# A change to a kernel

A Trainium2 kernel in raw Bass. Each change is traced through the code before it is run; then its result is given, and at the end why.

## The kernel

This version passes the check below. Parts that the changes do not touch are left out, as marked.

~~~python
import concourse.bass as bass
from concourse import mybir
from contextlib import ExitStack
F32 = mybir.dt.float32
F32R = mybir.dt.float32r
I32 = mybir.dt.int32
ALU = mybir.AluOpType
ACT = mybir.ActivationFunctionType
AX_X = mybir.AxisListType.X
PE, DVE, ACTE = mybir.EngineType.PE, mybir.EngineType.DVE, mybir.EngineType.Activation
P = 128
class Steps:
    def __init__(self, eng, sem):
        self.eng, self.sem, self.n = eng, sem, 0
    def then(self, ins):
        ins.then_inc(self.sem, 1)
        self.n += 1
        self.eng.wait_ge(self.sem, self.n)
def macaron_kernel(nc, x_in, w_q12, w_k12, w_v, lq1, lk1, lq2, lk2, Wr, br, W1, b1, W2, b2, gamma, beta, out):
    BATCHES, S, D = x_in.shape
    E, F, _ = W1.shape
    TB = S // P
    NT = BATCHES * TB
    N = BATCHES * S
    FC = F // P
    PAIRS = 2 * TB
    GB = BATCHES // 2
    GN = GB * S
    REGION = GN + P
    ROW = D + 1
    GSLOTS = 2 * GN // P + E - 1
    SLOTS = 2 * GSLOTS
    RING = 8
    EPS = 1e-5
    SCALE = float(D) ** -0.25
# ... lines 36 to 42 stand in the diff
    ctx = ExitStack()
    with ctx:
        def sb(name, cols, dt=F32, parts=P):
            return ctx.enter_context(nc.sbuf_tensor(name, [parts, cols], dt))
        def sem(name):
            return ctx.enter_context(nc.semaphore(name))
        banks = ctx.enter_context(nc.psum_tensor("banks", [P, 8 * 512], F32))
        def bank(i, a=0, b=512):
# ... lines 51 to 60 stand in the diff
        wr = tgt[0:E, 0:D]
        b1r = tgt[0:E * FC, 6 * D:7 * D]
        Mh, Ml = sb("Mh", 2 * D, F32R), sb("Ml", 2 * D, F32R)
        wv = sb("wv", D)
        ident, ones, upper = sb("ident", P), sb("ones", P), sb("upper", P)
# ... lines 66 to 70 left out
        rowbuf = sb("rowbuf", 2 * TB * 2 * ROW)
        dest = sb("dest", NT * 2, I32)
        G = E * TB
        lg, eq, oh1, oh2, cnt, pos = (sb(n, G) for n in ("lg", "eq", "oh1", "oh2", "cnt", "pos"))
        run = lg
        first, segm = sb("first", G), sb("segm", G)
        m1, m2, kk, ex, den = (sb(n, TB) for n in ("m1", "m2", "kk", "ex", "den"))
        wts = sb("wts", NT * 2)
        slotf, slot = sb("slotf", BATCHES * 2 * TB), sb("slot", BATCHES * 2 * TB, I32)
        carry, base = sb("carry", E), sb("base", E)
        carry_i = sb("carry_i", 2 * E, I32)
        GT = GN // P
        tile128 = sb("tile128", GT)
# ... lines 84 to 97 stand in the diff
        scratch = sb("scratch", 5 * S + 2 * TB * QG * P)
        p1 = [scratch[:, i * S:(i + 1) * S] for i in range(3)]
        p2 = [scratch[:, (3 + i) * S:(4 + i) * S] for i in range(2)]
        dT = [scratch[:, 5 * S + g * TB * QG * P:5 * S + (g + 1) * TB * QG * P] for g in range(2)]
        at = [0]
# ... lines 103 to 109 stand in the diff
        zb = sb("zb", PAIRS * D)
        zat = [0]
        def lent_z(n):
            zat[0] += n
            return zb[0:1, zat[0] - n:zat[0]]
        cmp1, after, found = zb[:, 0:E * GT], lent(PAIRS * E), lent(PAIRS)
        zat[0] = E * GT
        cmp2 = lent_z(GSLOTS * E)
        assert at[0] <= 5 * S
        eidf, offf, roff = lent_z(GSLOTS), lent_z(GSLOTS), lent_z(GSLOTS)
        free = 5 * S
        zs = [zb, scratch[:, free:free + PAIRS * D], scratch[:, free + PAIRS * D:free + 2 * PAIRS * D], scratch[:, 0:PAIRS * D]]
        free += 2 * PAIRS * D
        sums = [sum_r] + [scratch[:, free + i * TB * D:free + (i + 1) * TB * D] for i in range(BATCHES - 1)]
        nb = sb("nb", 2 * TB)
        l1, l2 = sb("l1", TB), sb("l2", TB)
# ... lines 126 to 150 stand in the diff
        went_by = sem("went_by")
        z_loaded = [sem(f"z_loaded{h}") for h in range(2)]
        y_sent = [sem(f"y_sent{r}") for r in range(RING)]
        y_written = [sem(f"y_written{r}") for r in range(RING)]
        x_v = x_in.rearrange("b (p j) d -> b p (j d)", p=P)
        out_v = out.rearrange("b (p j) d -> b p (j d)", p=P)
        results_v = results.rearrange("(b p j) d -> b p (j d)", p=P, b=BATCHES)
        row_places = [t.rearrange("p (j k r) -> p j k r", j=TB, k=2)
# ... lines 159 to 173 stand in the diff
        xt_v = xt.rearrange("p (r c) -> p r c", r=RING)
        def by_expert(t):
            return t[:, :].rearrange("p (e t) -> p e t", e=E)
        def by_tile(t):
            return t[:, :].rearrange("p (e t) -> p t e", e=E)
        def over_experts(t):
# ... lines 180 to 188 stand in the diff
            return 16 * -(-(T - r) // RING)
        def y_gone(T):
            r = T % RING
            return (y_written[r], sent(T, r)) if T - RING < SLOTS else (y_sent[r], sent(T, r) - sent(SLOTS, r))
        N_SMALL = 10
        GROUPS = TB // QG
# ... lines 195 to 202 left out
        LAST_AT = GSLOTS + 6
        def wait_apart(eng, *waits):
            for sem, v in waits:
                eng.wait_ge(sem, v)
            eng.sem_inc(went_by, 1)
        block = ctx.enter_context(nc.Block())
        @block.sync
        def _(sp):
            for b in range(BATCHES):
                sp.dma_start(x[:, b * TB * D:(b + 1) * TB * D], x_v[b]).then_inc(x_loaded[b], 16)
            sp.dma_start(raw1.rearrange("f (g d) -> f g d", d=D), W1.rearrange("e (c f) d -> f (e c) d", f=P)).then_inc(w_loaded, 16)
            sp.dma_start(raw2.rearrange("d (e f) -> d e f", e=E), W2.rearrange("e d f -> d e f")).then_inc(w_loaded, 16)
            sp.dma_start(qkw[:, 0:2 * D], w_q12).then_inc(small_loaded, 16)
            sp.dma_start(qkw[:, 2 * D:4 * D], w_k12).then_inc(small_loaded, 16)
            sp.dma_start(wv[:, :], w_v).then_inc(small_loaded, 16)
            for i, l in enumerate((lq1, lk1, lq2, lk2)):
# ... lines 219 to 225 stand in the diff
            def pad(g, e):
                at = sp.value_load(carry_i[0:1, g * E + e:g * E + e + 1], min_val=0, max_val=E * REGION)
                sp.dma_start(rows[g][bass.ds(at, P), :], padrows[:, :]).then_inc(pads_sent, 16)
            def group_ready(p, g):
                sp.wait_ge(table_ready, 2 * p + g + 1)
                sp.wait_ge(pads_sent, 16 * (2 + E * (2 * p + g + 1)))
                for par in range(2):
                    sp.wait_ge(rows_sent[par], 16 * PAIRS * (2 * p + g + 1))
            def load(p, s):
                T, g = SLOTS * p + s, s // GSLOTS
                r = T % RING
                at = sp.value_load(row_of[0:1, s:s + 1], min_val=0, max_val=E * REGION)
                if T >= RING:
                    wait_apart(sp, (xT_ps, T - RING + 1))
                if T >= RING and p:
                    wait_apart(sp, y_gone(T))
                sp.dma_start(xt[:, r * ROW:(r + 1) * ROW], rows[g][bass.ds(at, P), :]).then_inc(xt_loaded[r], 16)
            def write_y(s):
                r = s % RING
                wait_apart(sp, (y_sb, s + 1))
                sp.dma_start(yrows[s // GSLOTS][s % GSLOTS * P:(s % GSLOTS + 1) * P, :], ys[:, r * D:(r + 1) * D]).then_inc(y_written[r], 16)
            def all_sent(g):
                for r in range(RING):
                    sp.wait_ge(y_sent[r], sent(SLOTS + GSLOTS * (g + 1), r) - sent(SLOTS, r))
            def pads(p, g):
                sp.wait_ge(counts_ready, 2 * p + g + 1)
# ... lines 252 to 255 left out
            sp.wait_ge(wT_ps, 2 * E)
            for s in range(SLOTS):
# ... lines 258 to 264 left out
            for s in range(SLOTS - Y_BEHIND, SLOTS):
# ... lines 266 to 268 left out
            sp.wait_ge(dT_ps, TB * BATCHES)
            for s in range(SLOTS):
                if s == 30:
                    sp.wait_ge(counts_ready, 4)
# ... lines 273 to 277 left out
                if s == GSLOTS + 10:
                    all_sent(0)
                    for b in range(GB):
                        sp.dma_start(zs[b][:, :], results_v[b]).then_inc(zs_loaded[b], 16)
            all_sent(1)
            for b in range(GB, BATCHES):
                sp.dma_start(zs[b][:, :], results_v[b]).then_inc(zs_loaded[b], 16)
            for b in range(BATCHES):
                sp.wait_ge(x_done, b + 1)
                sp.dma_start(out_v[b], x[:, b * TB * D:(b + 1) * TB * D]).then_inc(stored, 16)
            sp.wait_ge(stored, 16 * BATCHES)
        @block.gpsimd
        def _(pool):
            steps = Steps(pool, pool_step)
            pool.memset(ident[:, :], 0.0)
# ... lines 293 to 298 left out
            pool.iota(dest[:, :], [[2 * S, BATCHES], [2, TB], [1, 2]], base=0, channel_multiplier=2 * TB)
            pool.iota(base[:, :], [[REGION, E]], base=0, channel_multiplier=0, allow_small_or_imprecise_dtypes=True)
            pool.iota(first[:, :], [[-1, E], [0, TB]], base=E, channel_multiplier=0, allow_small_or_imprecise_dtypes=True)
            pool.iota(tile128[:, :], [[P, GT]], base=0, channel_multiplier=0, allow_small_or_imprecise_dtypes=True)
            steps.then(pool.iota(sidx[:, :], [[1, GSLOTS]], base=0, channel_multiplier=0, allow_small_or_imprecise_dtypes=True))
            pool.affine_select(out=ident[:, :], in_=ident[:, :], compare_op=ALU.not_equal, fill=1.0, base=0,
# ... lines 305 to 307 left out
            pool.iota(padrows[:, D:ROW].bitcast(I32), [[0, 1]], base=2 * N, channel_multiplier=1)
            steps.then(pool.affine_select(out=by_expert(segm), in_=by_expert(segm), compare_op=ALU.not_equal, fill=0.0, base=0,
                                          pattern=[[0, E], [1, TB]], channel_multiplier=0))
            pool.nop().then_inc(masks_made, 1)
            def rstd(n):
# ... lines 313 to 316 left out
                pool.tensor_scalar(nm[n % LN], nm[n % LN], -1.0, 0.0, ALU.mult, ALU.add).then_inc(ln_rstd, 1)
            def add_beta(p, b):
                pool.wait_ge(rows_ready, BATCHES * p + b + 1)
                xb = x[:, b * TB * D:(b + 1) * TB * D].rearrange("p (j d) -> p j d", j=TB)
                pool.tensor_tensor(xb, xb, betab[:, :].unsqueeze(1).broadcast_to([P, TB, D]), ALU.add).then_inc(beta_added, 1)
            def scatter(p, b, pieces=range(2 * TB)):
                if pieces[0] == 0:
                    wait_apart(pool, (slots_ready, BATCHES * p + b + 1), (rows_copied, BATCHES * p + b + 1))
# ... lines 325 to 328 left out
            def gather(b, pieces):
                for i in pieces:
# ... lines 331 to 333 left out
                    if i % TB == 0 and b:
                        wait_apart(pool, (z_used, 2 * b + i // TB - 1))
                    pool.indirect_dma_start(zb[:, i * D:(i + 1) * D], None, yrows[b // GB],
                                            bass.IndirectOffsetOnAxis(slot[:, b * PAIRS + i:b * PAIRS + i + 1], 0)).then_inc(z_loaded[i // TB], 16)
# ... lines 338 to 340 left out
            def send(s):
                T = SLOTS + s
                r = T % RING
                wait_apart(pool, (y_sb, T + 1))
# ... lines 345 to 347 left out
            def value_scale(b, g):
# ... lines 349 to 352 left out
                pool.tensor_tensor(so[:, part], so[:, part], r1[:, part], ALU.mult).then_inc(so_ready, 1)
            def merge_add(b):
                pool.wait_ge(scaled, b)
                rb = sum_r[:, :].rearrange("p (j d) -> p j d", j=TB)
                steps.then(pool.tensor_tensor(rb, rb, gammab[:, :].unsqueeze(1).broadcast_to([P, TB, D]), ALU.mult))
                pool.wait_ge(beta_added, b + 1)
                xb = x[:, b * TB * D:(b + 1) * TB * D]
                pool.tensor_tensor(xb, xb, sum_r[:, :], ALU.add).then_inc(merged, 1)
            def add_tokens(b):
                pool.wait_ge(weighted, b + 1)
                pool.tensor_tensor(sums[b][:, :], sums[b][:, :], tgt[:, b * TB * D:(b + 1) * TB * D], ALU.add).then_inc(token_added, 1)
            def gain(b):
                pool.wait_ge(scaled, BATCHES + b)
                rb = sums[b][:, :].rearrange("p (j d) -> p j d", j=TB)
                pool.tensor_tensor(rb, rb, gammab[:, :].unsqueeze(1).broadcast_to([P, TB, D]), ALU.mult).then_inc(gained, 1)
# ... lines 368 to 371 left out
            for s in range(SLOTS):
                wait_apart(pool, (y_sb, s + 1))
# ... lines 374 to 407 left out
            assert n == 4 * BATCHES - 1
            for s in range(SLOTS):
# ... lines 410 to 431 left out
        @block.scalar
        def _(act):
            act.dma_start(wr[:, :], Wr).then_inc(router_loaded, 16)
            act.dma_start(b1r, b1.rearrange("e (c f) -> (e c) f", f=P)).then_inc(router_loaded, 16)
            act.dma_start(brb[:, :], br.partition_broadcast(P)).then_inc(router_loaded, 16)
# ... lines 437 to 445 stand in the diff
                    ins = act.activation(dst(j), src[:, j * D:(j + 1) * D], ACT.Identity, scale=rs[n % LN][:, j:j + 1], bias=nm[n % LN][:, j:j + 1])
                return ins
            def make_rows(p, b, n, tiles=range(TB)):
                if p:
# ... lines 450 to 453 left out
            def make_xn(b, n, tiles=range(TB)):
                ins = normalise(lambda j: xn[b % 2][:, j * D:(j + 1) * D], x[:, b * TB * D:(b + 1) * TB * D], n, tiles)
                if tiles[-1] == TB - 1:
                    ins.then_inc(xn_ready, 1)
            def copy_rows(p, b):
                act.wait_ge(rows_ready, BATCHES * p + b + 1)
                rb = rows_of(p, b)[:, :, 0, 0:D]
                act.activation(rows_of(p, b)[:, :, 1, 0:D], rb, ACT.Copy)
                act.activation(tgt[:, b * TB * D:(b + 1) * TB * D].rearrange("p (j d) -> p j d", j=TB), rb, ACT.Copy).then_inc(rows_copied, 1)
            def copy_tgtT(a, i):
                act.wait_ge(tgtT_ps, 2 * a + i + 1)
                act.activation(tgtT[:, i * 512:(i + 1) * 512], bank(rows_bank(a)), ACT.Copy).then_inc(tgtT_sb, 1)
# ... lines 466 to 498 stand in the diff
            def copy_xm(b):
                for m in range(4):
                    act.wait_ge(xm_ps, 4 * b + m + 1)
                    act.activation(xmh[:, m * 512:(m + 1) * 512], bank(m), ACT.Copy).then_inc(xmh_sb, 1)
            def dT_copy(b, i):
                act.wait_ge(dT_ps, TB * b + i + 1)
                if b and i % QG == 0:
                    act.wait_ge(oT_ps, GROUPS * (b - 1) + i // QG + 1)
                act.activation(dT[i // QG].rearrange("p (k q) -> p k q", k=TB)[:, :, (i % QG) * P:(i % QG + 1) * P],
                               banks[:, 4 * 512:6 * 512].rearrange("p (k q) -> p k q", k=TB), ACT.Copy).then_inc(dT_sb, 1)
            def o_copy(b, g):
                act.wait_ge(oT_ps, GROUPS * b + g + 1)
                act.activation(oT[g], bank(6), ACT.Copy).then_inc(oT_sb, 1)
            def squares(b, g):
                act.wait_ge(o_ps, GROUPS * b + g + 1)
                for q in range(QG):
                    i = g * QG + q
                    ins = act.activation(oT[g][:, q * D:(q + 1) * D], bank(o_bank(b, g), q * P, (q + 1) * P), ACT.Square,
                                         scale=r1[:, i:i + 1], accum_out=ss[:, i:i + 1])
                ins.then_inc(ss_ready, 1)
            def attention(b, n):
                def probabilities(i):
                    t = TB * b + i
                    for m, (pp, ll) in enumerate(((p1[t % 3], l1), (p2[t % 2], l2))):
                        act.wait_ge(nb_ready, 2 * t + m + 1)
                        if m == 0 and t >= 3:
                            act.wait_ge(dT_ps, t - 2)
                        if m == 1 and t >= 2:
                            act.wait_ge(diff_ready, t - 1)
                        act.activation(pp, banks[:, 2 * m * 512:(2 * m + 2) * 512], ACT.Exp,
                                       bias=nb[:, 2 * i + m:2 * i + m + 1], scale=1.0,
# ... lines 530 to 532 left out
                for i in range(TB):
                    if b == 0 and i == 0:
                        for r in range(RING):
                            act.wait_ge(y_written[r], sent(SLOTS, r))
# ... lines 537 to 566 left out
            def weigh(f, tiles):
                act.wait_ge(zs_loaded[f], 16)
                for j in tiles:
                    c = (f * TB + j) * 2
                    ins = act.activation(sums[f][:, j * D:(j + 1) * D], zs[f][:, 2 * j * D:(2 * j + 1) * D], ACT.Copy, scale=wts[:, c:c + 1])
# ... lines 572 to 582 left out
            act.wait_ge(masks_made, 1)
            act.activation(ss[:, :], nhalf[:, :], ACT.Identity)
            act.wait_ge(wr_ps, 1)
# ... lines 586 to 594 left out
            act.wait_ge(table_ready, 2)
# ... lines 596 to 609 left out
            for s in range(-2, SLOTS):
                step(1, s)
# ... lines 612 to 620 left out
                if s == GSLOTS - 1:
                    act.wait_ge(table_ready, 4)
                for f in range(GB):
# ... lines 624 to 626 left out
                    scale = s - LAST_AT - 18 - 10 * f
                    if 0 <= scale < 2:
                        rescale(f, range(4 * scale, 4 * scale + 4))
# ... lines 630 to 633 left out
        def _(pe):
            def three(o, ah, al, bh, bl):
                pe.matmul(o, ah, bh, start=True, stop=False)
                pe.matmul(o, ah, bl, start=False, stop=False)
                return pe.matmul(o, al, bh, start=False, stop=True)
            def router_weights():
                pe.wait_ge(masks_made, 1)
                pe.wait_ge(router_loaded, 48)
                pe.transpose(bank(4, 0, E), wr[:, :], ident[0:E, 0:E])
                pe.transpose(bank(4, E, E + E * FC), b1r, ident[0:E * FC, 0:E * FC]).then_inc(wr_ps, 1)
            def weights(experts):
                pe.wait_ge(w_loaded, 32)
                for g in experts:
                    if g >= 2:
                        pe.wait_ge(w1_sb, g - 1)
                        pe.wait_ge(w2_sb, g - 1)
                    for c in range(FC):
                        k = g * FC + c
                        ins = pe.transpose(bank(g % 2, c * P, (c + 1) * P), raw1[:, k * D:(k + 1) * D], ident[:, :])
                    ins.then_inc(wT_ps, 1)
                    for c in range(FC):
                        k = g * FC + c
                        ins = pe.transpose(bank(2 + g % 2, c * P, (c + 1) * P), raw2[:, k * P:(k + 1) * P], ident[:, :])
                    ins.then_inc(wT_ps, 1)
            def turn_rows(a, i):
# ... lines 659 to 661 left out
                elif a:
                    pe.wait_ge(tgtT_sb, 2 * a)
                    if rows_bank(a) == 7:
                        pe.wait_ge(slots_ready, a)
                for j in range(4):
                    ins = pe.transpose(bank(rows_bank(a), j * P, (j + 1) * P), rows_of(*divmod(a, BATCHES))[:, 4 * i + j, 0, 0:D], ident[:, :])
                ins.then_inc(tgtT_ps, 1)
            def logits(a):
                pe.wait_ge(tgtT_sb, 2 * a + 2)
                if a:
                    pe.wait_ge(slots_ready, a)
# ... lines 673 to 676 left out
            def prefix(a):
                pe.wait_ge(cnt_ready, a + 1)
                pe.matmul(bank(7, 0, G), upper[:, :], cnt[:, :], start=True, stop=True)
                pe.matmul(bank(7, G, 2 * G), ones[:, :], cnt[:, :], start=True, stop=True).then_inc(prefix_ps, 1)
            def turn_x(T):
# ... lines 682 to 728 stand in the diff
                    pe.wait_ge(dT_sb, TB * b - 2)
                for t in range(TB):
                    ins = pe.transpose(bank(4 + t // 4, (t % 4) * P, (t % 4 + 1) * P), xn[b % 2][:, t * D:(t + 1) * D], ident[:, :])
                ins.then_inc(xnT_ps, 1)
            def multiply_M(b):
                pe.wait_ge(xnTh_sb, b + 1)
                pe.wait_ge(xnTl_sb, b + 1)
                for m in range(4):
# ... lines 737 to 739 left out
                    three(bank(m), Mh[:, c], Ml[:, c], xnTh[:, h], xnTl[:, h]).then_inc(xm_ps, 1)
            def scores(b, i):
                for m in range(2):
                    if i:
                        pe.wait_ge(p_ready, 2 * (TB * b + i) + m - 1)
                    for h in range(2):
                        c, k = slice(m * S + i * P, m * S + (i + 1) * P), slice(h * 512, (h + 1) * 512)
                        ins = three(bank(2 * m + h), xmh[:, c], xml[:, c], xnTh[:, k], xnTl[:, k])
                    ins.then_inc(s_ps, 1)
            def turn(b, i):
# ... lines 750 to 753 left out
                for k in range(TB):
                    ins = pe.transpose(bank(4 + k // 4, (k % 4) * P, (k % 4 + 1) * P), p1[t % 3][:, k * P:(k + 1) * P], ident[:, :])
                ins.then_inc(dT_ps, 1)
            def values(b, g, half):
                if half == 0:
                    pe.wait_ge(dT_sb, TB * b + (g + 1) * QG)
                    if GROUPS * b + g:
                        pe.wait_ge(values_added, GROUPS * b + g)
                for k in range(half * TB // 2, (half + 1) * TB // 2):
                    ins = pe.matmul(bank(6), xn[b % 2][:, k * D:(k + 1) * D], dT[g][:, k * QG * P:(k + 1) * QG * P],
# ... lines 764 to 766 left out
            def multiply_Wv(b, g):
                pe.wait_ge(oT_sb, GROUPS * b + g + 1)
                if o_bank(b, g) == 7:
                    pe.wait_ge(slots_ready, BATCHES + b)
                for q in range(QG):
# ... lines 772 to 807 left out
            pe.wait_ge(router_ready, 1)
            for i in range(2):
                turn_rows(0, i)
            for b in range(BATCHES):
# ... lines 812 to 815 left out
                if b == 1:
                    pe.wait_ge(lam_in, 1)
                    pe.matmul(bank(5, 0, 2), ones[:, :], lamp[:, :], start=True, stop=True).then_inc(lam_ps, 1)
                    pe.wait_ge(small_loaded, 16 * N_SMALL)
                    for m in range(4):
                        ins = pe.transpose(bank(4, m * D, (m + 1) * D), qkw[:, m * D:(m + 1) * D], ident[:, :])
# ... lines 822 to 825 left out
            pe.wait_ge(w1_sb, E)
            pe.wait_ge(w2_sb, E)
            pe.wait_ge(qkT_sb, 1)
            for m in range(2):
                ins = pe.matmul(bank(3, m * D, (m + 1) * D), qkwT[:, m * D:(m + 1) * D], qkwT[:, (2 + m) * D:(3 + m) * D], start=True, stop=True)
            ins.then_inc(M_ps, 1)
            pe.wait_ge(M_sb, 1)
# ... lines 833 to 839 stand in the diff
            for b in range(BATCHES):
                attention(b)
            b, a = BATCHES - 1, 2 * BATCHES - 1
            turn(b, TB - 1)
            for half in range(2):
                values(b, 1, half)
# ... lines 846 to 852 stand in the diff
                    pe.wait_ge(table_ready, 4)
                step(1, s)
                if s == TURN_AT + 3:
                    logits(a)
                if s == CHOOSE_AT + 3:
                    prefix(a)
        @block.vector
        def _(dve):
            steps = Steps(dve, dve_step)
# ... lines 862 to 868 stand in the diff
                dve.wait_ge(small_loaded, 16 * N_SMALL)
                dve.tensor_scalar(gammab[:, :], gammab[:, :], 0.5, None, ALU.mult)
                dve.tensor_scalar(betab[:, :], betab[:, :], 0.5, None, ALU.mult)
                dve.tensor_tensor(lamp[:, 0:1], lamv[:, 0:1], lamv[:, 1:2], ALU.mult)
# ... lines 873 to 881 stand in the diff
                steps.then(dve.tensor_scalar(nlam[:, :], nlam[:, :], -LAMBDA_INIT, None, ALU.add))
            def linked(ins):
                ins.then_inc(dve_step, 1)
                steps.n += 1
                wait_apart(dve, (dve_step, steps.n))
# ... lines 887 to 903 left out
            def read_logits(a):
                dve.wait_ge(logits_ps, a + 1)
                dve.tensor_tensor(by_expert(lg), bank(7, 0, G).rearrange("p (e t) -> p e t", e=E), over_tiles(brb), ALU.add).then_inc(lg_read, 1)
            def choose(a):
                dve.wait_ge(lg_read, a + 1)
                for m, oh in ((m1, oh1), (m2, oh2)):
# ... lines 910 to 912 left out
                    steps.then(dve.tensor_tensor(eq[:, :], eq[:, :], first[:, :], ALU.mult))
# ... lines 914 to 916 left out
                    if oh is oh1:
                        steps.then(dve.scalar_tensor_tensor(lg[:, :], oh1[:, :], -3.0e38, lg[:, :], ALU.mult, ALU.add))
                        yield
                dve.tensor_tensor(cnt[:, :], oh1[:, :], oh2[:, :], ALU.add).then_inc(cnt_ready, 1)
                dve.tensor_tensor(ex[:, :], m2[:, :], m1[:, :], ALU.subtract).then_inc(gap_ready, 1)
                yield
            def place(a, b):
# ... lines 924 to 926 left out
                dve.tensor_copy(rows_of(p, b)[:, :, :, D].bitcast(I32), dest_v[:, b * TB:(b + 1) * TB, :])
                dve.wait_ge(gap_exp, a + 1)
                steps.then(dve.tensor_scalar(den[:, :], ex[:, :], 1.0, None, ALU.add))
# ... lines 930 to 932 left out
                dve.tensor_tensor(w[:, :, 1], ex[:, :], den[:, :], ALU.mult)
                yield
                dve.wait_ge(prefix_ps, a + 1)
                totals = bank(7, G, 2 * G)
                steps.then(dve.tensor_tensor_scan(run[:, :], segm[:, :], totals, 0.0, ALU.mult, ALU.add))
                steps.then(dve.tensor_tensor(pos[:, :], run[:, :], totals, ALU.subtract))
                yield
                steps.then(dve.tensor_tensor(pos[:, :], pos[:, :], bank(7, 0, G), ALU.add))
                steps.then(dve.tensor_tensor(by_expert(pos), by_expert(pos), over_tiles(carry), ALU.add))
                yield
                steps.then(dve.tensor_tensor(carry[:, :], carry[:, :], by_expert(run)[:, :, TB - 1], ALU.add))
                sf = slotf[:, b * PAIRS:(b + 1) * PAIRS]
                sv = sf.rearrange("p (t k) -> p t k", k=2)
                for k, oh in enumerate((oh1, oh2)):
                    steps.then(dve.tensor_tensor(eq[:, :], oh[:, :], pos[:, :], ALU.mult))
                    steps.then(dve.tensor_reduce(sv[:, :, k], by_tile(eq), AX_X, ALU.add))
                    yield
                dve.tensor_copy(slot[:, b * PAIRS:(b + 1) * PAIRS], sf).then_inc(slots_ready, 1)
# ... lines 951 to 958 left out
            def table(g):
                mine = slice(g * GSLOTS, (g + 1) * GSLOTS)
                dve.tensor_copy(carry_i[:, g * E:(g + 1) * E], carry[:, :]).then_inc(counts_ready, 1)
                steps.then(dve.tensor_tensor(carry[:, :], carry[:, :], base[:, :], ALU.subtract))
# ... lines 963 to 966 left out
                steps.then(dve.tensor_reduce(ntile[:, :], c1, AX_X, ALU.add))
                dve.tensor_scalar(shift[:, g * E:(g + 1) * E], ntile[:, :], float(P), float(REGION), ALU.mult, ALU.subtract)
                steps.then(dve.tensor_tensor_scan(tend[:, :], onesE[:, :], ntile[0:1, :], 0.0, ALU.mult, ALU.add))
# ... lines 970 to 973 left out
                steps.then(dve.tensor_reduce(eidf[:, :], c2, AX_X, ALU.add))
                yield
                steps.then(dve.tensor_tensor(c2, c2, ntile[0:1, :].unsqueeze(1).broadcast_to([1, GSLOTS, E]), ALU.mult))
                steps.then(dve.tensor_reduce(offf[:, :], c2, AX_X, ALU.add))
                yield
                steps.then(dve.tensor_tensor(offf[:, :], sidx[:, :], offf[:, :], ALU.subtract))
                steps.then(dve.tensor_scalar(offf[:, :], offf[:, :], float(P), None, ALU.mult))
# ... lines 981 to 988 stand in the diff
                mine = slotf[:, b * PAIRS:(b + 1) * PAIRS]
                past = after.rearrange("p (i e) -> p i e", e=E)[:, :, 1:E]
                steps.then(dve.tensor_tensor(past, mine.unsqueeze(2).broadcast_to([P, PAIRS, E - 1]),
                                             base[:, 1:E].unsqueeze(1).broadcast_to([P, PAIRS, E - 1]), ALU.is_ge))
                yield
                g = b // GB
                steps.then(dve.tensor_tensor(past, past, shift[:, g * E:(g + 1) * E - 1].unsqueeze(1).broadcast_to([P, PAIRS, E - 1]), ALU.mult))
                yield
                steps.then(dve.tensor_reduce(found[:, :], past, AX_X, ALU.add))
                yield
# ... lines 999 to 1034 stand in the diff
            def first_result(b, tiles, z, r):
                for j in tiles:
                    c = (b * TB + j) * D
                    ins = dve.scalar_tensor_tensor(r[:, j * D:(j + 1) * D], z[:, 2 * j * D:(2 * j + 1) * D], w(b, j, 0), tgt[:, c:c + D], ALU.mult, ALU.add)
                return ins
            def second_result(b, tiles, z, r):
                for j in tiles:
                    rj = r[:, j * D:(j + 1) * D]
                    ins = dve.scalar_tensor_tensor(rj, z[:, (2 * j + 1) * D:(2 * j + 2) * D], w(b, j, 1), rj, ALU.mult, ALU.add)
                return ins
            def merge_tiles(b, tiles):
# ... lines 1046 to 1048 left out
                second_result(b, tiles, zb, sum_r).then_inc(z_used, 1)
                dve.wait_ge(z_used, 2 * b + h + 1)
                return tile_stats(st_r, sum_tile, tiles)
            def center(n, r, tiles=range(TB)):
                dve.wait_ge(ln_stats, n + 1)
                for j in tiles:
                    rj = r[:, j * D:(j + 1) * D]
                    ins = dve.scalar_tensor_tensor(rj, rj, mv[n % LN][:, j, 0:1], gammab[:, :], ALU.subtract, ALU.mult)
                steps.then(ins)
            def add_centered(b, n, r, tiles=range(TB)):
                dve.wait_ge(ln_rstd, n + 1)
                for j in tiles:
                    xj = x_tile(b)(j)
                    ins = dve.scalar_tensor_tensor(xj, r[:, j * D:(j + 1) * D], rs[n % LN][:, j:j + 1], xj, ALU.mult, ALU.add)
                return ins
            def first_merge(n):
                pairs = [range(j, j + 2) for j in range(0, TB, 2)]
                for h in range(2):
# ... lines 1067 to 1071 left out
                    for t in half:
                        ins = second_result(0, t, zb, sum_r)
                        if t is half[-1]:
                            ins.then_inc(z_used, 1)
                            dve.wait_ge(z_used, h + 1)
# ... lines 1077 to 1132 left out
            def xnT_rest(b):
                dve.wait_ge(xnTh_sb, b + 1)
                dve.tensor_tensor(xnTl[:, :], banks[:, 4 * 512:6 * 512], xnTh[:, :].bitcast(F32), ALU.subtract).then_inc(xnTl_sb, 1)
            def xm_rest(b):
                for m in range(4):
                    h = slice(m * 512, (m + 1) * 512)
                    dve.wait_ge(xmh_sb, 4 * b + m + 1)
                    dve.tensor_tensor(xml[:, h], bank(m), xmh[:, h].bitcast(F32), ALU.subtract).then_inc(xml_sb, 1)
# ... lines 1141 to 1148 left out
            def attention(b, n):
# ... lines 1150 to 1154 left out
                def difference(i):
# ... lines 1156 to 1162 left out
                    dve.scalar_tensor_tensor(pp, p2[i % 2], cc[:, c], pp, ALU.mult, ALU.add).then_inc(diff_ready, 1)
# ... lines 1164 to 1218 left out
            dve.scalar_tensor_tensor(Ml[:, :], bank(3, 0, 2 * D), SCALE, Mh[:, :].bitcast(F32), ALU.mult, ALU.subtract).then_inc(M_sb, 1)
# ... lines 1220 to 1288 left out
~~~

## The check

Each version is built for the chip and then run in the instruction-level simulator with its race detector on. The run must end, and the outputs must be finite and agree with the reference within bounds. A version can fail by a data race, a semaphore race, a deadlock, NaN or inf, wrong values, a read of memory that it has not written, or a refusal by the build. The simulator fills memory that was never written with NaN and refuses most reads of bytes that still belong to an earlier tile.

## Change 1, to the kernel above

~~~diff
--- before.py
+++ after.py
@@ -36,7 +36,7 @@
     LAMBDA_INIT = 0.8
     OUT_GAIN = (1.0 - LAMBDA_INIT) ** -2
     QG = 4
-    assert D == P and S == TB * P and F % P == 0 and SLOTS % 2 == 0 and TB % QG == 0
+    assert D == P and S == TB * P and F % P == 0 and SLOTS % 2 == 0 and FC % 2 == 0 and TB % QG == 0
     rows = [nc.dram_tensor(f"rows{g}", [E * REGION + P, ROW], F32).ap() for g in range(2)]
     yrows = [nc.dram_tensor(f"yrows{g}", [GSLOTS * P, D], F32).ap() for g in range(2)]
     results = nc.dram_tensor("results", [2 * N, D], F32).ap()
@@ -51,10 +51,9 @@
             return banks[:, i * 512 + a:i * 512 + b]
         x = sb("x", NT * D)
         tgt = sb("tgt", NT * D)
-        w1h, w1l = sb("w1h", E * F, F32R), sb("w1l", E * F, F32R)
-        w2T = sb("w2T", E * FC * D)
-        BIAS = FC + D
-        biases = sb("biases", E * BIAS)
+        W2_AT, B1_AT, B2_AT = F, F + FC * D, F + FC * D + FC
+        BLOCK = B2_AT + D
+        blocks = sb("blocks", E * BLOCK)
         gammab, betab = sb("gammab", D), sb("betab", D)
         brb = sb("brb", E)
         wrT = sb("wrT", E)
@@ -84,14 +83,12 @@
         ntile, tend, onesE = sb("ntile", E), sb("tend", E, parts=1), sb("onesE", E, parts=1)
         shift = sb("shift", 2 * E)
         sidx = sb("sidx", GSLOTS, parts=1)
-        weights_at = sb("weights_at", SLOTS, I32, parts=1)
-        biases_at = sb("biases_at", SLOTS, I32, parts=1)
+        block_at = sb("block_at", SLOTS, I32, parts=1)
         row_of = sb("row_of", SLOTS, I32, parts=1)
         padrows = sb("padrows", ROW)
         xn = [sb(f"xn{i}", TB * D) for i in range(2)]
         sum_r = sb("sum_r", TB * D)
         xnTh, xnTl = sb("xnTh", S, F32R), sb("xnTl", S, F32R)
-        xh, xl = xnTh[:, 0:2 * P], xnTl[:, 0:2 * P]
         tgtT = sum_r
         xmh, xml = sb("xmh", 2 * S, F32R), sb("xml", 2 * S, F32R)
         qkw, qkwT = xn[0][:, 0:4 * D], xn[0][:, 4 * D:8 * D]
@@ -103,7 +100,7 @@
         def lent(n):
             at[0] += n
             return scratch[:, at[0] - n:at[0]]
-        xt, hs, hT, ys = lent(RING * ROW), lent(2 * F), lent(2 * F), lent(RING * D)
+        xt, xT, w1s, hT, ys = lent(RING * ROW), lent(2 * P), lent(2 * F), lent(2 * F), lent(RING * D)
         assert at[0] <= 5 * S
         more_rows = scratch[:, 2 * E * F:2 * E * F + 2 * TB * 2 * ROW]
         raw1, raw2 = scratch[:, 0:E * F], scratch[:, E * F:2 * E * F]
@@ -126,25 +123,25 @@
         r1, r2, cc = sb("r1", TB), sb("r2", TB), sb("cc", TB)
         oT = [t[:, 0:QG * P] for t in dT]
         ss, so = sb("ss", TB), sb("so", TB)
-        (router_loaded, router_ready, w_loaded, small_loaded, masks_made, pool_step, dve_step, wT_ps, w_half, w1_sb, w2_sb, wr_ps,
+        (router_loaded, router_ready, w_loaded, small_loaded, masks_made, pool_step, dve_step, wT_ps, w1_sb, w2_sb, wr_ps,
          lam_in, lam_ps, lam_exp, ln_stats, ln_rstd, rows_ready, rows_copied, tgtT_ps, tgtT_sb, logits_ps, lg_read,
          gap_ready, gap_exp, cnt_ready, prefix_ps, slots_ready, table_ready, pads_sent,
-         xT_ps, xh_ready, xl_ready, h_ps, h_sb, hT_ps, hT_sb, y_ps, y_sb,
+         xT_ps, xT_sb, hT_ps, hT_sb, y_ps, y_sb,
          z_used, xn_ready, xnT_ps, xnTh_sb, xnTl_sb, qkT_ps, qkT_sb, M_ps, M_sb, xm_ps, xmh_sb, xml_sb,
          s_ps, nb_ready, p_ready, diff_ready, dT_ps, dT_sb, oT_ps, oT_sb, o_ps, values_added, beta_added,
          ss_ready, so_ready, weighted, token_added, scaled, gained, merged, x_done, stored) = (sem(n) for n in (
-            "router_loaded", "router_ready", "w_loaded", "small_loaded", "masks_made", "pool_step", "dve_step", "wT_ps", "w_half",
+            "router_loaded", "router_ready", "w_loaded", "small_loaded", "masks_made", "pool_step", "dve_step", "wT_ps",
             "w1_sb", "w2_sb", "wr_ps", "lam_in", "lam_ps", "lam_exp", "ln_stats", "ln_rstd", "rows_ready",
             "rows_copied", "tgtT_ps", "tgtT_sb", "logits_ps", "lg_read", "gap_ready", "gap_exp", "cnt_ready",
-            "prefix_ps", "slots_ready", "table_ready", "pads_sent", "xT_ps", "xh_ready",
-            "xl_ready", "h_ps", "h_sb", "hT_ps", "hT_sb", "y_ps", "y_sb", "z_used", "xn_ready",
+            "prefix_ps", "slots_ready", "table_ready", "pads_sent", "xT_ps", "xT_sb",
+            "hT_ps", "hT_sb", "y_ps", "y_sb", "z_used", "xn_ready",
             "xnT_ps", "xnTh_sb", "xnTl_sb", "qkT_ps", "qkT_sb", "M_ps", "M_sb", "xm_ps", "xmh_sb", "xml_sb",
             "s_ps", "nb_ready", "p_ready", "diff_ready", "dT_ps", "dT_sb", "oT_ps", "oT_sb", "o_ps",
             "values_added", "beta_added", "ss_ready", "so_ready", "weighted", "token_added", "scaled", "gained", "merged", "x_done", "stored"))
         zs_loaded = [sem(f"zs_loaded{b}") for b in range(BATCHES)]
         counts_ready = sem("counts_ready")
         found_rows = sem("found_rows")
-        h_rest = sem("h_rest")
+        hT_first, w1_first, w1_rest = sem("hT_first"), sem("w1_first"), sem("w1_rest")
         x_loaded = [sem(f"x_loaded{b}") for b in range(BATCHES)]
         xt_loaded = [sem(f"xt_loaded{r}") for r in range(RING)]
         rows_sent = [sem(f"rows_sent{par}") for par in range(2)]
@@ -159,15 +156,23 @@
                       for t in (rowbuf[:, 0:TB * 2 * ROW], rowbuf[:, TB * 2 * ROW:], more_rows[:, 0:TB * 2 * ROW], more_rows[:, TB * 2 * ROW:])]
         def rows_bank(a):
             return 6 if a < BATCHES else 7
-        def hT_at(k, c):
-            return bank(1, k * P, (k + 1) * P) if c == FC - 1 else bank(4 + k, c * P, (c + 1) * P)
+        def xT_of(T):
+            return xT[:, T % 2 * P:(T % 2 + 1) * P]
+        def staged(T, c, n=1):
+            return w1s[:, T % 2 * F + c * P:T % 2 * F + (c + n) * P]
+        def hT_at(T, c):
+            return bank(2 + 2 * (T % 2) + 2 * c // FC, c % (FC // 2) * P, (c % (FC // 2) + 1) * P)
+        def hT_of(T, c):
+            return hT[:, (T % 2 * FC + c) * P:(T % 2 * FC + c + 1) * P]
+        def y_at(T):
+            return bank((6, 1)[T % 2], 0, D)
         def o_bank(b, g):
             return 7 if (b, g) == (BATCHES - 1, GROUPS - 1) else 6
         def rows_of(p, b):
             return row_places[b % 2 if p else b]
         mv = [mvs[:, i * 2 * TB:(i + 1) * 2 * TB].rearrange("p (j c) -> p j c", c=2) for i in range(LN)]
         rs, nm = ([t[:, i * TB:(i + 1) * TB] for i in range(LN)] for t in (rss, nms))
-        bias_v = biases[:, :].rearrange("p (e c) -> p e c", e=E)
+        blocks_v = blocks[:, :].rearrange("p (e c) -> p e c", e=E)
         dest_v = dest[:, :].rearrange("p (t k) -> p t k", k=2)
         assert BATCHES == 4
         slot_v = slot[:, :].rearrange("p (a j k) -> p a j k", a=BATCHES, k=2)
@@ -180,9 +185,9 @@
             return t[:, :].unsqueeze(2).broadcast_to([P, TB, E])
         def over_tiles(t):
             return t[:, :].unsqueeze(2).broadcast_to([P, E, TB])
-        def expert_offset(eng, table, step, s):
+        def expert_offset(eng, s):
             _, values = nc.values_load_multi_w_load_instructions(
-                table[0:1, s:s + 1], engines=[eng], min_val=0, max_val=(E - 1) * step,
+                block_at[0:1, s:s + 1], engines=[eng], min_val=0, max_val=(E - 1) * BLOCK,
                 skip_runtime_bounds_check_because="VectorE clamps the table to the last expert")
             return values[0]
         def sent(T, r):
@@ -219,7 +224,7 @@
                 sp.dma_start(lamv[:, i:i + 1], l.rearrange("(d a) -> d a", a=1)).then_inc(small_loaded, 16)
             sp.dma_start(gammab[:, :], gamma.partition_broadcast(P)).then_inc(small_loaded, 16)
             sp.dma_start(betab[:, :], beta.partition_broadcast(P)).then_inc(small_loaded, 16)
-            sp.dma_start(bias_v[:, :, FC:BIAS], b2.partition_broadcast(P)).then_inc(small_loaded, 16)
+            sp.dma_start(blocks_v[:, :, B2_AT:BLOCK], b2.partition_broadcast(P)).then_inc(small_loaded, 16)
             sp.wait_ge(masks_made, 1)
             for g in range(2):
                 sp.dma_start(rows[g][E * REGION:, :], padrows[:, :]).then_inc(pads_sent, 16)
@@ -437,9 +442,7 @@
             def weights(experts):
                 for g in experts:
                     act.wait_ge(wT_ps, 2 * g + 1)
-                    act.activation(w1h[:, g * F:(g + 1) * F], bank(g % 2), ACT.Copy).then_inc(w_half, 1)
-                    act.wait_ge(wT_ps, 2 * g + 2)
-                    act.activation(w2T[:, g * F:(g + 1) * F], bank(2 + g % 2), ACT.Copy).then_inc(w2_sb, 1)
+                    act.activation(blocks_v[:, g, 0:F], bank(g % 2), ACT.Copy).then_inc(w1_sb, 1)
             def normalise(dst, src, n, tiles=range(TB)):
                 act.wait_ge(ln_rstd, n + 1)
                 for j in tiles:
@@ -466,33 +469,31 @@
             def gap(a):
                 act.wait_ge(gap_ready, a + 1)
                 act.activation(ex[:, :], ex[:, :], ACT.Exp).then_inc(gap_exp, 1)
-            def xh_part(T):
+            def copy_xT(T):
                 act.wait_ge(xT_ps, T + 1)
                 if T >= 2:
-                    act.wait_ge(h_ps, T - 1)
-                act.activation(xh[:, (T % 2) * P:(T % 2 + 1) * P], bank(0, 0, P), ACT.Copy).then_inc(xh_ready, 1)
-            def h_copy(T):
-                k = T % 2
-                act.wait_ge(h_ps, T + 1)
+                    act.wait_ge(hT_ps, 2 * T - 2)
+                act.activation(xT_of(T), bank(0, 0, P), ACT.Copy).then_inc(xT_sb, 1)
+            def stage_first(T, at):
                 if T >= 2:
-                    act.wait_ge(hT_ps, T - 1)
-                act.activation(hs[:, k * F:(k + 1) * F], bank(2 + k), ACT.Copy).then_inc(h_sb, 1)
-            def relu_last(p, s):
-                T = SLOTS * p + s
-                k, c = T % 2, FC - 1
-                at = expert_offset(ACTE, biases_at, BIAS, s)
-                act.wait_ge(hT_ps, T + 1)
+                    act.wait_ge(hT_ps, 2 * T - 2)
+                act.activation(staged(T, 0, FC // 2), blocks[:, bass.ds(at, F // 2)], ACT.Copy).then_inc(w1_first, 1)
+            def relu_first(T, at):
+                act.wait_ge(hT_ps, 2 * T + 1)
                 if T >= 2:
                     act.wait_ge(y_ps, T - 1)
-                act.activation(hT[:, k * F + c * P:k * F + (c + 1) * P], hT_at(k, c), ACT.Relu,
-                               bias=biases[:, c:][:, bass.ds(at, 1)], scale=1.0).then_inc(h_rest, 1)
+                for c in range(FC // 2):
+                    ins = act.activation(hT_of(T, c), hT_at(T, c), ACT.Relu, bias=blocks[:, B1_AT + c:][:, bass.ds(at, 1)], scale=1.0)
+                ins.then_inc(hT_first, 1)
+            e_at = {}
             def step(p, s):
+                t = SLOTS * p + s
                 if s + 2 < SLOTS:
-                    xh_part(SLOTS * p + s + 2)
+                    e_at[s + 2] = expert_offset(ACTE, s + 2)
+                    copy_xT(t + 2)
+                    stage_first(t + 2, e_at[s + 2])
                 if 0 <= s + 1 < SLOTS:
-                    h_copy(SLOTS * p + s + 1)
-                if s >= 0:
-                    relu_last(p, s)
+                    relu_first(t + 1, e_at.pop(s + 1))
             def copy_xnT(b):
                 act.wait_ge(xnT_ps, b + 1)
                 act.activation(xnTh[:, :], banks[:, 4 * 512:6 * 512], ACT.Copy).then_inc(xnTh_sb, 1)
@@ -682,47 +683,34 @@
                 r = T % RING
                 pe.wait_ge(xt_loaded[r], 16 * (T // RING + 1))
                 if T:
-                    pe.wait_ge(xl_ready, T)
+                    pe.wait_ge(xT_sb, T)
                 pe.transpose(bank(0, 0, P), xt_v[:, r, 0:D], ident[:, :]).then_inc(xT_ps, 1)
-            def first(T, at):
-                k = T % 2
-                pe.wait_ge(xl_ready, T + 1)
+            def first(T):
+                pe.wait_ge(xT_sb, T + 1)
+                pe.wait_ge(w1_first, T + 1)
+                pe.wait_ge(w1_rest, T + 1)
+                for c in range(FC):
+                    ins = pe.matmul(hT_at(T, c), staged(T, c), xT_of(T), start=True, stop=True)
+                    if (c + 1) % (FC // 2) == 0:
+                        ins.then_inc(hT_ps, 1)
+            def second(T, at):
+                pe.wait_ge(hT_first, T + 1)
+                pe.wait_ge(hT_sb, T + 1)
                 if T >= 2:
-                    pe.wait_ge(h_sb, T - 1)
-                three(bank(2 + k), xh[:, k * P:(k + 1) * P], xl[:, k * P:(k + 1) * P],
-                      w1h[:, bass.ds(at, F)], w1l[:, bass.ds(at, F)]).then_inc(h_ps, 1)
-            def turn_h(T):
-                k = T % 2
-                pe.wait_ge(h_sb, T + 1)
-                if T:
-                    pe.wait_ge(h_rest, T)
-                if T >= 2:
-                    pe.wait_ge(hT_sb, T - 1)
+                    pe.wait_ge(y_sb, T - 1)
                 for c in range(FC):
-                    ins = pe.transpose(hT_at(k, c), hs[:, k * F + c * P:k * F + (c + 1) * P], ident[:, :])
-                ins.then_inc(hT_ps, 1)
-            def second(T, at):
-                k = T % 2
-                pe.wait_ge(hT_sb, T + 1)
-                pe.wait_ge(h_rest, T + 1)
-                if T:
-                    pe.wait_ge(y_sb, T)
-                for c in range(FC):
-                    ins = pe.matmul(bank(6, 0, D), hT[:, k * F + c * P:k * F + (c + 1) * P],
-                                    w2T[:, c * D:][:, bass.ds(at, D)], start=(c == 0), stop=(c == FC - 1))
+                    ins = pe.matmul(y_at(T), hT_of(T, c), blocks[:, W2_AT + c * D:][:, bass.ds(at, D)], start=(c == 0), stop=(c == FC - 1))
                 ins.then_inc(y_ps, 1)
             w_at = {}
             def step(p, s):
                 t = SLOTS * p + s
                 if s + 2 < SLOTS:
                     turn_x(t + 2)
-                    w_at[s + 2] = expert_offset(PE, weights_at, F, s + 2)
+                    w_at[s + 2] = expert_offset(PE, s + 2)
                 if 0 <= s + 1 < SLOTS:
-                    first(t + 1, w_at[s + 1])
-                if 0 <= s < SLOTS:
-                    turn_h(t)
-                if s >= 1:
-                    second(t - 1, w_at.pop(s - 1))
+                    first(t + 1)
+                if s >= 0:
+                    second(t, w_at.pop(s))
             def turn_xn(b):
                 pe.wait_ge(xn_ready, b + 1)
                 if b:
@@ -833,7 +821,7 @@
             pe.wait_ge(lam_exp, 1)
             pe.wait_ge(slots_ready, BATCHES)
             pe.wait_ge(table_ready, 2)
-            for s in range(-2, SLOTS + 1):
+            for s in range(-2, SLOTS):
                 step(0, s)
             turn_xn(0)
             multiply_M(0)
@@ -846,7 +834,7 @@
             multiply_Wv(b, 1)
             pe.wait_ge(slots_ready, a)
             pe.wait_ge(table_ready, 3)
-            for s in range(-2, SLOTS + 1):
+            for s in range(-2, SLOTS):
                 if s in (TURN_AT, TURN_AT + 2):
                     turn_rows(a, (s - TURN_AT) // 2)
                 if s == GSLOTS - 2:
@@ -862,7 +850,7 @@
             def router_weights():
                 dve.wait_ge(wr_ps, 1)
                 dve.tensor_copy(wrT[:, :], bank(4, 0, E))
-                dve.tensor_copy(bias_v[:, :, 0:FC], bank(4, E, E + E * FC).rearrange("p (e c) -> p e c", e=E))
+                dve.tensor_copy(blocks_v[:, :, B1_AT:B2_AT], bank(4, E, E + E * FC).rearrange("p (e c) -> p e c", e=E))
                 dve.tensor_copy(carry[:, :], base[:, :]).then_inc(router_ready, 1)
                 dve.wait_ge(router_ready, 1)
             def small_weights():
@@ -873,9 +861,8 @@
                 dve.tensor_tensor(lamp[:, 1:2], lamv[:, 2:3], lamv[:, 3:4], ALU.mult).then_inc(lam_in, 1)
             def weights(experts):
                 for g in experts:
-                    dve.wait_ge(w_half, g + 1)
-                    dve.tensor_tensor(w1l[:, g * F:(g + 1) * F], bank(g % 2), w1h[:, g * F:(g + 1) * F].bitcast(F32),
-                                      ALU.subtract).then_inc(w1_sb, 1)
+                    dve.wait_ge(wT_ps, 2 * g + 2)
+                    dve.tensor_copy(blocks_v[:, g, W2_AT:W2_AT + F], bank(2 + g % 2)).then_inc(w2_sb, 1)
             def minus_lambda():
                 dve.wait_ge(lam_exp, 1)
                 steps.then(dve.tensor_tensor(nlam[:, :], lame[:, 1:2], lame[:, 0:1], ALU.subtract))
@@ -981,8 +968,7 @@
                 yield
                 steps.then(dve.scalar_tensor_tensor(roff[:, :], eidf[:, :], float(REGION), offf[:, :], ALU.mult, ALU.add))
                 dve.tensor_scalar(row_of[:, mine], roff[:, :], float(E * REGION), None, ALU.min)
-                dve.tensor_scalar(weights_at[:, mine], eidf[:, :], float(E - 1), float(F), ALU.min, ALU.mult)
-                steps.then(dve.tensor_scalar(biases_at[:, mine], eidf[:, :], float(E - 1), float(BIAS), ALU.min, ALU.mult))
+                steps.then(dve.tensor_scalar(block_at[:, mine], eidf[:, :], float(E - 1), float(BLOCK), ALU.min, ALU.mult))
                 dve.tensor_copy(carry[:, :], base[:, :]).then_inc(table_ready, 1)
                 yield
             def find(b):
@@ -999,36 +985,35 @@
                 dve.wait_ge(rows_sent[b % 2], 16 * PAIRS * (b // GB + 1))
                 dve.tensor_tensor(slot[:, b * PAIRS:(b + 1) * PAIRS], found[:, :], mine, ALU.add).then_inc(found_rows, 1)
                 yield
-            def x_rest(T):
-                k = T % 2
-                dve.wait_ge(xh_ready, T + 1)
-                dve.tensor_tensor(xl[:, k * P:(k + 1) * P], bank(0, 0, P), xh[:, k * P:(k + 1) * P].bitcast(F32),
-                                  ALU.subtract).then_inc(xl_ready, 1)
-            def relu(T, at):
-                k = T % 2
-                dve.wait_ge(hT_ps, T + 1)
+            def stage_rest(T, at):
+                if T == SLOTS:
+                    dve.wait_ge(dT_ps, TB * BATCHES)
+                if T >= 2:
+                    dve.wait_ge(hT_ps, 2 * T - 2)
+                dve.tensor_copy(staged(T, FC // 2, FC // 2), blocks[:, F // 2:][:, bass.ds(at, F // 2)]).then_inc(w1_rest, 1)
+            def relu_rest(T, at):
+                dve.wait_ge(hT_ps, 2 * T + 2)
                 if T >= 2:
                     dve.wait_ge(y_ps, T - 1)
-                for c in range(FC - 1):
-                    ins = dve.tensor_scalar(hT[:, k * F + c * P:k * F + (c + 1) * P], hT_at(k, c),
-                                            biases[:, c:][:, bass.ds(at, 1)], 0.0, ALU.add, ALU.max)
+                for c in range(FC // 2, FC):
+                    ins = dve.tensor_scalar(hT_of(T, c), hT_at(T, c), blocks[:, B1_AT + c:][:, bass.ds(at, 1)], 0.0, ALU.add, ALU.max)
                 ins.then_inc(hT_sb, 1)
             def add_b2(T, at):
-                k, r = T % 2, T % RING
+                r = T % RING
                 dve.wait_ge(y_ps, T + 1)
                 if T >= RING:
                     dve.wait_ge(*y_gone(T))
-                dve.tensor_tensor(ys[:, r * D:(r + 1) * D], bank(6, 0, D), biases[:, FC:][:, bass.ds(at, D)], ALU.add).then_inc(y_sb, 1)
-            b_at = {}
+                dve.tensor_tensor(ys[:, r * D:(r + 1) * D], y_at(T), blocks[:, B2_AT:][:, bass.ds(at, D)], ALU.add).then_inc(y_sb, 1)
+            e_at = {}
             def step(p, s):
                 t = SLOTS * p + s
+                if s >= 1:
+                    add_b2(t - 1, e_at.pop(s - 1))
                 if s + 2 < SLOTS:
-                    x_rest(t + 2)
-                if 0 <= s < SLOTS:
-                    b_at[s] = expert_offset(DVE, biases_at, BIAS, s)
-                    relu(t, b_at[s])
-                if s >= 1:
-                    add_b2(t - 1, b_at.pop(s - 1))
+                    e_at[s + 2] = expert_offset(DVE, s + 2)
+                    stage_rest(t + 2, e_at[s + 2])
+                if 0 <= s + 1 < SLOTS:
+                    relu_rest(t + 1, e_at[s + 1])
             def w(b, j, k):
                 c = (b * TB + j) * 2 + k
                 return wts[:, c:c + 1]
~~~

### Trace

1. The diff in order.
   - The assert gains `FC % 2 == 0`.
   - `w1h`, `w1l`, `w2T` and `biases` become one fp32 `blocks`, holding per expert W1, W2, b1 and b2.
   - `weights_at` and `biases_at` become `block_at`; `xh` and `xl` go.
   - Scratch lends `xT` and `w1s` in place of `hs`.
   - Semaphores `w_half, xh_ready, xl_ready, h_ps, h_sb, h_rest` go; `xT_sb, hT_first, w1_first, w1_rest` come.
   - `hT_at` moves to banks 2 to 5, and y to banks 6 and 1.
   - The b2 load and the b1 copy go to `blocks`.
   - ACT copies W1, x and half the staged weights, and relus half; DVE copies W2, stages the rest, relus the rest and adds b2.
   - PE computes hT directly, runs one step fewer, and `second` moves a step earlier.

2. Shapes. `banks[:, 4 * 512:6 * 512]` with k=TB gives TB=8, S=1024. A copy of F columns out of one bank fits F=512, FC=4. E is not printed; E=8 fits `2 * E * F + 2 * TB * 2 * ROW` = 12320 inside 13312 scratch columns. Then GSLOTS=39, SLOTS=78, BLOCK=512+512+4+128=1156. Lent columns: xt 1032, xT 256, w1s 1024, hT 1024, ys 1024, then `after` 128 and `found` 16, which is 4504 of 5120. SBUF shrinks: 9248 columns replace 13344.

3. Do the dynamic slices stay inside? The largest `at` is 7·1156=8092. The b2 slice starts at 1028 and ends at 8092+1028+128=9248, exactly the buffer. `blocks[:, F // 2:]` from 8092 over 256 columns ends at 8604. In bounds.

4. Values. Raw W1 transposes give [d, f]; `pe.matmul(hT_at(T, c), staged(T, c), xT_of(T), ...)` gives [f, token]. b1 is per partition f, so both relus fit. `second` uses hT as the stationary operand and `W2_AT + c * D` as [f, d], giving [token, d]. c=0,1 land in bank 2+2k and c=2,3 in 3+2k, since 2·c//4 is 0 or 1. Each hT matmul is a one-matmul group, so a later `start` clears bits, not the data; the Trainium skill's PSUM page says so. The results are right, and plain fp32 replaces a split product.

5. Who writes `blocks` before each read? PE reads W2 after `pe.wait_ge(w2_sb, E)`. ACT reads W1, which it wrote itself, behind `copy_xT`'s wait on `xT_ps`, which PE raises after its own wait for `w1_sb` E. DVE reads the upper half of W1, written by ACT, while its own `weights` now waits only on `wT_ps`. Does anything order that? PE waits `w1_sb` E before the `M_ps` matmul, and DVE reads that bank 3 result to make `Ml`, then increments `M_sb`, which PE awaits before step 0. The line waiting for `M_ps` is left out, but the bank 3 read needs it. b1 reaches ACT through PE's `router_ready`; b2 reaches DVE through `small_loaded`. Ordered.

6. `w1s` and `xT` slots. T=0 and T=1 write without a slot wait. Those bytes were raw1 columns. DVE's `weights` reached `wT_ps` 16, and ACT's `copy_xT` waits `xT_ps`, behind all weight transposes. T=2 waits `hT_ps` 2, the end of `first(0)`; T=40 waits 78, the end of `first(38)`; T=155 waits 308. In pass 1 the bytes were p1: DVE's `if T == SLOTS` waits `dT_ps` 32, and ACT follows `xT_ps` from a transpose after every `turn`. `zs[3]` covers columns 0 to 2047, and its load follows `all_sent(1)`, hence the last `y_sb`. No open writer.

7. PSUM reuse. `first(T)` overwrites the banks of T-2; PE already waited `hT_first` and `hT_sb` to T-1 in `second(T-2)`. Bank 0 is guarded by `xT_sb` T. `second(T)` waits `y_sb` T-1, the completion of `add_b2(T-2)` on the same y bank. hT in SBUF waits `y_ps` T-1. Each pair closes on its own count.

8. Changes of phase. Bank 1 now holds y of T=77 when pass 0 ends, and `multiply_M(0)` writes it. PE no longer has a step SLOTS, but waits `xnTl_sb` 1, set by DVE's `xnT_rest`. If that follows DVE's step loop, `add_b2(77)` is earlier in the DVE queue. The calling line is left out; any position before the loop's end would be odd. Before pass 1, banks 1 to 3 were read by Exp, finished before the last `turn`; banks 4 and 5 are covered by `dT_sb`.

9. Deadlock, step s. DVE's `add_b2(s-1)` needs PE `second(s-1)`, which needs relus from step s-2. PE `first(s+1)` needs staging from step s-1. `second(s)` needs relus and `add_b2(s-2)` from DVE step s-1. First trip -2: turn and stage 0. Last: PE 77 runs `second(77)`; `add_b2(77)` needs DVE step 78, as the older `s >= 1` form also did. No cycle.

10. Table reads moved earlier. ACT formerly read slot s in step s; now step s reads s+2. The printed ACT loop calls `step(1, s)` and only later tests `if s == GSLOTS - 1: act.wait_ge(table_ready, 4)`. So step 37 reads `block_at[39]` before that wait. Is there another order? PE's wait stands before its step 37, but ACT's earlier waits reach only PE step 36: no help.

11. Through DVE: ACT step 36 runs `relu_first` for slot 37, which needs `first`, which needs `w1_rest` for slot 37, posted in DVE step 35. If `table(1)` ends before that, the read is ordered. SP's `if s == 30: sp.wait_ge(counts_ready, 4)` stands before the load of slot 30. In the passing code DVE step 28 needed that load, so the table's first segment precedes step 28. The visible yields leave about six segments. At one a step `table_ready` lands near step 33, ahead of 35. The driver lines are left out, so this is likely, not proved. Slot 40, read in step 38, follows `xT_ps` of slot 39 and so PE's wait.

12. Semaphores: each new one has one incrementing engine, so no wait can be met by mixed increments. `w1_sb` and `w2_sb` now match the engines that read the banks PE rewrites.

13. Forecast. The riskiest new access is ACT's early read of `block_at[39]`; the closing line is `pe.wait_ge(w1_rest, T + 1)`, provided DVE finishes its table by step 35. A data race there is the leading failure; the bank 1 handover comes next. A pass is more likely.

Verdict before the run: it passes the check (chance of passing: 64 in 100).

### Result

The version passed the check. It also gave the right result on a Trainium2 chip.

## Why change 1 passed

A near version failed with a data race:

~~~text
RaceCondition: Single-core race (core 0)
WRITE(scratch) without proper synchronization with prior op READ(scratch) which is PE instruction #1702, but this WRITE is only synchronized with PE instructions through #1697.
Prior Instruction I-14660 :  PE Matmult out=[dt.float32@banks_set+2560:[[4096, 128], [1, 128]]] in=[dt.float32@ident_set:[[128, 128], [1, 128]], dt.float32@scratch_set+1536:[[13312, 128], [1, 128]]] start_tensor_calc=True stop_tensor_calc=True is_transpose=True tile_size=(128, 128) tile_position=(0, 0) 
[cut]
~~~

From that version to this one:

~~~diff
--- before.py
+++ after.py
@@ -987,4 +987,6 @@
                 yield
             def stage_rest(T, at):
+                if T == SLOTS:
+                    dve.wait_ge(dT_ps, TB * BATCHES)
                 if T >= 2:
                     dve.wait_ge(hT_ps, 2 * T - 2)
~~~

`w1s` lies in scratch columns 1288 to 2311, which attention uses for `p1`. At T=78 `stage_rest` writes `staged(78, 2, 2)`, columns 1544 to 1799, inside `p1[1]`. Its ordinary wait, `hT_ps` at 2·78−2=154, is met by pass 0's `first(76)`, so it orders nothing in attention. The line that does is `if T == SLOTS:` with `dve.wait_ge(dT_ps, TB * BATCHES)`: 32 counts, the end of the last `turn`.

The near version lacks just those two lines. Its message names the prior read: a PE transpose from scratch+1536 into banks+2560. That is bank 5, column 0, hence k=4, reading columns 1536 to 1663 of `p1[1]`; the last `turn`, t=31, uses it because 31 % 3 = 1. The writer is not named; DVE's T=78 copy is likely, as T=79's half starts at 2056.

ACT's half is ordered otherwise: `copy_xT` comes before `stage_first` and waits on an `xT_ps` transpose that PE issues after the last `turn`. The rule, that this write to `scratch` must be synchronized with the prior PE read, comes from the message; the addresses come from the code.

The trace in hindsight. The forecast was right. Step 6 decided it: it names the `T == SLOTS` wait, the 32 counts and ACT's separate route, and the near version's race is what that line prevents. Step 13 nevertheless ranked `block_at[39]` as riskiest.

Step 11 is false in "The visible yields leave about six segments": four `yield` lines of `table` are printed, and `table_ready` is raised just before the fourth. Its "near step 33" was therefore a guess. The order of the table against DVE step 35 rests on left-out driver lines, as does step 8's place for `xnT_rest`. The passing run settles both doubts for the simulator; the chip result was right too, which does not prove the order.

To carry over. When a buffer borrowed from another phase is written by a new instruction, check its first write in each phase: a slot-reuse wait counted on the earlier phase does not cover the readers in between, so look for a wait on the last of them, on each engine that writes.
